# A change to a kernel

A Trainium2 kernel in raw Bass. Each change is traced through the code before it is run; then its result is given, and at the end why.

## The inputs

From the reference program:

~~~python
kernel_name = 'mk_vit_tower_d1_tok_img1024_r4_8afc2c'
~~~

The reference program's inputs, by name, type and shape:

~~~text
x: float32 [64, 3, 96, 96]
L0_tok_ln1_w: float32 [768]
L0_tok_ln1_b: float32 [768]
L0_tok_lin_w: float32 [768, 256]
L0_tok_lin_b: float32 [256]
L0_tok_ln2_w: float32 [256]
L0_tok_ln2_b: float32 [256]
L0_tok_pos_embedding: float32 [1, 37, 256]
L0_tok_cls_token: float32 [1, 1, 256]
L0_attn_Wq: float32 [256, 256]
L0_attn_bq: float32 [256]
L0_attn_Wk: float32 [256, 256]
L0_attn_bk: float32 [256]
L0_attn_Wv: float32 [256, 256]
L0_attn_bv: float32 [256]
L0_attn_Wo: float32 [256, 256]
L0_attn_bo: float32 [256]
L0_ffn_Wg: float32 [256, 1024]
L0_ffn_bg: float32 [1024]
L0_ffn_Wu: float32 [256, 1024]
L0_ffn_bu: float32 [1024]
L0_ffn_Wd: float32 [1024, 256]
L0_ffn_bd: float32 [256]
L0_ffn_Wq: float32 [256, 512]
L0_ffn_keys: float32 [4, 64, 2, 64]
L0_ffn_down_embed: float32 [1024, 256]
L0_ffn_up_embed: float32 [1024, 256]
~~~

## The kernel

This version passes the check below. Parts that the changes do not touch are left out, as marked.

~~~python
from contextlib import ExitStack
import concourse.bass as bass
from concourse import mybir
F32 = mybir.dt.float32
BF16 = mybir.dt.bfloat16
ALU = mybir.AluOpType
ACT = mybir.ActivationFunctionType
AX = mybir.AxisListType.X
B, CH, IMG, P = 64, 3, 96, 16
NP_ = (IMG // P) ** 2
S = NP_ + 1
PD = P * P * CH
D = 256
H, DK = 16, 16
G = 3
R = G * S
C = R + 1
NA = -(-B // G)
KP = PD // 128
KD = D // 128
HC = H // KD
HB = H // 4
N = B * S
NB = -(-N // 128)
F = 1024
KF = F // 128
PH, NK, RET = 4, 64, 64
NE = 1024
XR = NE // NK
T8 = 8
EPS = 1e-5
BIG = 65536.0
def late(t, n):
    return not isinstance(t, int) or t >= n
def steps(engine, body, n, ahead, behind):
    first = -ahead
    lo = 4
    hi = n - ahead
    hi -= (hi - lo) % 2
    for t in range(first, lo):
        body(t // 2, t % 2, lambda k, t=t: 0 <= t + k < n)
    with engine.Fori(lo // 2, hi // 2) as j:
        for u in (0, 1):
            body(j, u, lambda k: True)
    for t in range(hi, n + behind):
        body(t // 2, t % 2, lambda k, t=t: 0 <= t + k < n)
def tile_at(j, u, k):
    q = u + k
    return 2 * j + q, j + q // 2, q % 2
def vit_tower(nc, I, out, h1_dram):
    with ExitStack() as ctx:
        def sb(name, shape, dt=F32):
            return ctx.enter_context(nc.sbuf_tensor(name, shape, dt))
        def sem(name):
            return ctx.enter_context(nc.semaphore(name))
        ident = sb("ident", [128, 128])
        nident = sb("nident", [C, C])
        headmask = sb("headmask", [128, HC])
# ... lines 59 to 66 left out
        wq = sb("wq", [128, KD, D])
        wk = sb("wk", [128, KD, D])
        wv = sb("wv", [128, KD, D])
        wo = sb("wo", [128, KD, D])
        bq = sb("bq", [128, KD])
        bk = sb("bk", [128, KD])
# ... lines 73 to 75 left out
        mask_b = sb("mask_b", [4, 2 * C + 2 * HB * C], BF16)
        sum_lhs = sb("sum_lhs", [C + 4, C], BF16)
# ... lines 78 to 98 left out
        rep_ready = sem("rep_ready")
# ... lines 100 to 105 left out
        with ExitStack() as ca:
            def sa(name, shape, dt=F32):
                return ca.enter_context(nc.sbuf_tensor(name, shape, dt))
            def pa(name, shape):
                return ca.enter_context(nc.psum_tensor(name, shape, F32))
# ... lines 111 to 128 left out
            qT = sa("qT", [128, KD, C])
            kT = sa("kT", [128, KD, C])
            qTb = sa("qTb", [128, KD, C], BF16)
            q_exp = sa("q_exp", [128, KD, HC, C])
            k_exp = sa("k_exp", [128, KD, HC, C], BF16)
            v_aug = sa("v_aug", [C, 2, H, DK + 1])
            mx = sa("mx", [C, H])
# ... lines 136 to 146 left out
            x_loaded = [ctx.enter_context(nc.semaphore(f"x_loaded{u}")) for u in (0, 1)]
            st1_ready = sem("st1_ready")
            mv1_ready = sem("mv1_ready")
            st2_ready = sem("st2_ready")
            mv2_ready = sem("mv2_ready")
            st3_ready = sem("st3_ready")
            mv3_ready = sem("mv3_ready")
            ve_ready = [ctx.enter_context(nc.semaphore(f"ve_ready{k}")) for k in range(3)]
# ... lines 155 to 161 left out
            y_ready = sem("y_ready")
# ... lines 163 to 166 left out
            hn_ready = sem("hn_ready")
            hnT_ps = sem("hnT_ps")
            hnT_ready = sem("hnT_ready")
            qk_ps = sem("qk_ps")
            v_ps = sem("v_ps")
            qk_ready = sem("qk_ready")
            qb_ready = sem("qb_ready")
            kexp_ready = sem("kexp_ready")
            qexp_ready = sem("qexp_ready")
            v_ready = sem("v_ready")
            s_ps = sem("s_ps")
            max_ready = sem("max_ready")
            diag_ready = sem("diag_ready")
            st_ps = sem("st_ps")
# ... lines 181 to 215 left out
            def _(sp):
                def load_x(t, j, u):
                    if late(t, 2):
                        sp.wait_ge(xn_ready, t - 1)
                    sp.dma_start(xin[:, u, :], I["x"][t, :, :]).then_inc(x_loaded[u], 16)
# ... lines 221 to 228 left out
                def body(j, u, has):
                    if has(4):
                        load_x(*tile_at(j, u, 4))
                    if has(-1):
                        store(*tile_at(j, u, -1))
# ... lines 234 to 239 left out
                for r in range(H // HB):
                    sp.dma_start(diag[C:C + 4, r * HB:(r + 1) * HB, :],
                                 mask_b[:, 2 * C + HB * C:2 * C + 2 * HB * C]
                                 .rearrange("p (a b) -> p a b", a=HB)).then_inc(mask_moved, 16)
                sp.wait_ge(const_c, 1)
                sp.dma_start(sum_lhs[C:C + 4, :], mask_b[:, C:2 * C]).then_inc(mask_moved, 16)
                steps(sp, body, NA, 4, 1)
                for u in (0, 1):
                    sp.wait_ge(h1_stored[u], 16 * ((NA + 1 - u) // 2))
            @block.gpsimd
            def _(pool):
                pool.memset(ln2_w[:, :], 0.0).then_inc(pos_zero, 1)
                pool.memset(pos_add[:, :], 0.0).then_inc(pos_zero, 1)
                pool.memset(pos[:, :], 0.0).then_inc(pos_zero, 1)
                pool.memset(sum_lhs[:, :], 1.0).then_inc(const_c, 1)
                pool.memset(eps[:, :], EPS).then_inc(const_f, 1)
                pool.memset(mhalf[:, :], -0.5).then_inc(const_f, 1)
                pool.wait_ge(const_f, 2)
                pool.wait_ge(w_a, n_loads_a)
                def make_rstd(k, t, var, dst):
                    pool.tensor_tensor(ve[:, k, :], var, eps[0:C, :], ALU.add).then_inc(ve_ready[k], 1)
                    pool.wait_ge(ve_ready[k], t + 1)
                    return pool.tensor_tensor(dst, ve[:, k, :], mhalf[0:C, :], ALU.pow)
                def body(j, u, has):
                    if has(1):
                        t, _, u1 = tile_at(j, u, 1)
                        pool.wait_ge(mv2_ready, t + 1)
                        make_rstd(1, t, mv2[:, u1, 1:2], rstd[:, 1, u1:u1 + 1]).then_inc(rstd2_ready, 1)
                    if has(3):
                        t, _, u3 = tile_at(j, u, 3)
                        pool.wait_ge(mv1_ready, t + 1)
                        make_rstd(0, t, mv1[:, u3, 1:2], rstd[:, 0, u3:u3 + 1]).then_inc(rstd1_ready, 1)
                    if has(1):
                        t, _, u1 = tile_at(j, u, 1)
                        pool.wait_ge(mv3_ready, t + 1)
                        make_rstd(2, t, mv3[:, u1, 1:2], rstd[:, 2, u1:u1 + 1]).then_inc(rstd3_ready, 1)
                    if has(0):
                        t = tile_at(j, u, 0)[0]
                        pool.wait_ge(max_ready, t + 1)
                        pool.tensor_tensor(diag[0:C, :, :],
                                           nident[:, :].unsqueeze(1).to_broadcast([C, H, C]),
                                           mx[:, :].unsqueeze(2).to_broadcast([C, H, C]),
                                           ALU.mult).then_inc(diag_ready, 1)
                    if has(1):
                        t, _, u1 = tile_at(j, u, 1)
                        pool.wait_ge(h_ready, t + 1)
                        if late(t, 2):
                            pool.wait_ge(h1_ready, t - 1)
                        pool.tensor_tensor(hb[:, u1, :], h[:, u1, :], bo[:, :], ALU.add).then_inc(hb_ready, 1)
                steps(pool, body, NA, 3, 1)
            @block.vector
            def _(dve):
                dve.wait_ge(w_a, n_loads_a)
                dve.tensor_copy(mask_b[:, :], mask_f[:, :]).then_inc(mask_ready, 1)
                dve.tensor_copy(ln1_b_rep[:, :, :],
                                ln1_b[:, :].unsqueeze(2).to_broadcast([128, KP, C])).then_inc(rep_ready, 1)
                dve.memset(v_aug[:, :, :, :], 1.0).then_inc(rep_ready, 1)
                dve.wait_ge(bias_ps, 1)
                dve.tensor_tensor(lin_bias[:, :], ps_l[0:C, 0:D], lin_bias[:, :], ALU.add).then_inc(rep_ready, 1)
                dve.tensor_tensor(lin_w[:, :, :], lin_w[:, :, :],
                                  ln1_w[:, :].unsqueeze(2).to_broadcast([128, KP, D]),
                                  ALU.mult).then_inc(fold_ready, 1)
                dve.wait_ge(w_b, n_loads_rows)
                dve.tensor_tensor(pos_add[:, :], pos_add[:, :], pos[:, :], ALU.add).then_inc(pos_ready, 1)
                dve.wait_ge(pos_ready, 1)
                dve.wait_ge(rep_ready, 3)
                def normalise(t, j, u):
                    dve.wait_ge(pv_ps, t + 1)
                    pv = ps_o[0:C, 0:H * (DK + 1)].rearrange("p (h d) -> p h d", h=H)
                    dve.reciprocal(rden[:, :], pv[:, :, DK]).then_inc(rden_ready, 1)
                    dve.wait_ge(rden_ready, t + 1)
                    dve.tensor_tensor(o[:, :].rearrange("p (h d) -> p h d", h=H), pv[:, :, 0:DK],
                                      rden[:, :].unsqueeze(2).to_broadcast([C, H, DK]),
                                      ALU.mult).then_inc(o_ready, 1)
                def row_max(t, j, u):
                    dve.wait_ge(s_ps, t + 1)
                    dve.tensor_reduce(mx[:, :], ps_s[0:C, :, 0:HB * C].rearrange("p b (h k) -> p b h k", h=HB),
                                      AX, ALU.max).then_inc(max_ready, 1)
                def residual(t, j, u):
                    dve.wait_ge(wo_ps, t + 1)
                    dve.wait_ge(hb_ready, t + 1)
                    if late(t, 2):
                        dve.wait_ge(h1_stored[u], 16 * j)
                    dve.tensor_tensor(h1[:, u, :], ps_o[0:C, 0:D], hb[:, u, :], ALU.add).then_inc(h1_ready, 1)
                def stats1(t, j, u):
                    dve.wait_ge(x_loaded[u], 16 * (j + 1))
                    dve.bn_stats(st1[:, u, 0:6], xin[:, u, 0:PD // 2])
                    if late(t, 3):
                        dve.wait_ge(st2_ready, t - 1)
                    dve.bn_stats(st1[:, u, 6:12], xin[:, u, PD // 2:PD]).then_inc(st1_ready, 1)
                def aggregate(ready, mv, st, done, t, u):
                    if isinstance(t, int):
                        dve.wait_ge(ready, t + 1)
                    dve.bn_aggr(mv[:, u, :], st[:, u, :]).then_inc(done, 1)
                def norm1(t, j, u):
                    dve.wait_ge(rstd1_ready, t + 1)
                    if late(t, 2):
                        dve.wait_ge(xT_ps, t - 1)
                        dve.wait_ge(st3_ready, t - 1)
                    dve.tensor_scalar(xn[:, u, :], xin[:, u, :], mv1[:, u, 0:1], rstd[:, 0, u:u + 1],
                                      ALU.subtract, ALU.mult).then_inc(xn_ready, 1)
                def embed(t, j, u):
                    dve.wait_ge(lin_ps, t + 1)
                    dve.tensor_tensor(y[:, :], ps_l[0:C, 0:D], lin_bias[:, :], ALU.add).then_inc(y_ready, 1)
                    dve.wait_ge(y_ready, t + 1)
                    dve.bn_stats(st2[:, u, :], y[:, :]).then_inc(st2_ready, 1)
                def layer_norm2(t, j, u):
                    if not isinstance(t, int):
                        dve.wait_ge(st1_ready, t + 3)
                    dve.wait_ge(rstd2_ready, t + 1)
                    dve.tensor_scalar(yn[:, :], y[:, :], mv2[:, u, 0:1], rstd[:, 1, u:u + 1],
                                      ALU.subtract, ALU.mult).then_inc(yn_ready, 1)
                def tokens(t, j, u):
                    dve.wait_ge(yn_ready, t + 1)
                    dve.tensor_tensor(yw[:, :], yn[:, :], ln2_w[:, :], ALU.mult).then_inc(yw_ready, 1)
                    dve.wait_ge(yw_ready, t + 1)
                    dve.tensor_tensor(h[:, u, :], yw[:, :], pos_add[:, :], ALU.add).then_inc(h_ready, 1)
                    dve.wait_ge(h_ready, t + 1)
                    dve.bn_stats(st3[:, u, :], h[:, u, :]).then_inc(st3_ready, 1)
                def norm3(t, j, u):
                    dve.wait_ge(rstd3_ready, t + 1)
                    dve.tensor_scalar(hn[:, :], h[:, u, :], mv3[:, u, 0:1], rstd[:, 2, u:u + 1],
                                      ALU.subtract, ALU.mult).then_inc(hn_ready, 1)
                def expand(t, j, u):
                    mask = headmask[:, :].unsqueeze(2).to_broadcast([128, HC, C])
                    dve.wait_ge(v_ps, t + 1)
                    dve.tensor_tensor(v_aug[:, u, :, 0:DK], ps_l[0:C, 0:D].rearrange("p (h d) -> p h d", h=H),
                                      bv[:, :].rearrange("p (h d) -> p h d", h=H), ALU.add).then_inc(v_ready, 1)
                    dve.wait_ge(qk_ready, t + 1)
                    for c in range(KD):
                        i = dve.tensor_tensor(k_exp[:, c, :, :], kT[:, c, :].unsqueeze(1).to_broadcast([128, HC, C]),
                                              mask, ALU.mult)
                    i.then_inc(kexp_ready, 1)
                    for c in range(KD):
                        i = dve.tensor_tensor(q_exp[:, c, :, :], qT[:, c, :].unsqueeze(1).to_broadcast([128, HC, C]),
                                              mask, ALU.mult)
                    i.then_inc(qexp_ready, 1)
                def body(j, u, has):
                    t1, u1 = tile_at(j, u, 1)[::2]
                    t3, u3 = tile_at(j, u, 3)[::2]
                    if has(1):
                        embed(*tile_at(j, u, 1))
                    if has(3):
                        stats1(*tile_at(j, u, 3))
                    if has(1):
                        aggregate(st2_ready, mv2, st2, mv2_ready, t1, u1)
                    if has(-1):
                        normalise(*tile_at(j, u, -1))
                    if has(1):
                        layer_norm2(*tile_at(j, u, 1))
                    if has(3):
                        aggregate(st1_ready, mv1, st1, mv1_ready, t3, u3)
                    if has(1):
                        tokens(*tile_at(j, u, 1))
                    if has(3):
                        norm1(*tile_at(j, u, 3))
                    if has(1):
                        aggregate(st3_ready, mv3, st3, mv3_ready, t1, u1)
                    if has(0):
                        row_max(*tile_at(j, u, 0))
                    if has(1):
                        norm3(*tile_at(j, u, 1))
                    if has(-1):
                        residual(*tile_at(j, u, -1))
                    if has(1):
                        expand(*tile_at(j, u, 1))
                steps(dve, body, NA, 3, 1)
            @block.scalar
            def _(act):
                def copy_xT(t, j, u):
                    act.wait_ge(xT_ps, t + 1)
                    if late(t, 1):
                        act.wait_ge(lin_ps, t)
                    act.activation(xT[:, 0:4, :], ps_x[:, 0:4 * C].rearrange("p (k c) -> p k c", k=4), ACT.Copy)
                    act.activation(xT[:, 4:KP, :], ps_y[:, 0:2 * C].rearrange("p (k c) -> p k c", k=2),
                                   ACT.Copy).then_inc(xT_ready, 1)
                def copy_oT(t, j, u):
                    act.wait_ge(oT_ps, t + 1)
                    act.activation(oT[:, :, :], ps_o[:, 0:KD * C].rearrange("p (k c) -> p k c", k=KD),
                                   ACT.Copy).then_inc(oT_ready, 1)
                def copy_hnT(t, j, u):
                    act.wait_ge(hnT_ps, t + 1)
                    act.activation(hnT[:, :, :], ps_y[:, 0:KD * C].rearrange("p (k c) -> p k c", k=KD),
                                   ACT.Copy).then_inc(hnT_ready, 1)
                def exp_scores(t, j, u):
                    act.wait_ge(st_ps, t + 1)
                    for b in range(4):
                        i = act.activation(pT[:, b * HB:(b + 1) * HB, :],
                                           ps_s[0:C, b, 0:HB * C].rearrange("p (h q) -> p h q", h=HB),
                                           ACT.Exp, scale=float(DK) ** -0.5)
                    i.then_inc(p_ready, 1)
                def copy_qk(t, j, u):
                    act.wait_ge(qk_ps, t + 1)
                    if late(t, 1):
                        act.wait_ge(qexp_ready, t)
                    for c in range(KD):
                        act.activation(kT[:, c, :], ps_x[:, (KD + c) * C:(KD + c + 1) * C], ACT.Identity,
                                       bias=bk[:, c:c + 1])
                    for c in range(KD):
                        i = act.activation(qT[:, c, :], ps_x[:, c * C:(c + 1) * C], ACT.Identity,
                                           bias=bq[:, c:c + 1])
                    i.then_inc(qk_ready, 1)
                    act.wait_ge(qk_ready, t + 1)
                    act.activation(qTb[:, :, :], qT[:, :, :], ACT.Copy).then_inc(qb_ready, 1)
                def body(j, u, has):
                    if has(-1):
                        copy_oT(*tile_at(j, u, -1))
                    if has(2):
                        copy_xT(*tile_at(j, u, 2))
                    if has(1):
                        copy_hnT(*tile_at(j, u, 1))
                    if has(0):
                        exp_scores(*tile_at(j, u, 0))
                    if has(1):
                        copy_qk(*tile_at(j, u, 1))
# ... lines 455 to 460 left out
            def _(pe):
                pe.wait_ge(w_a, n_loads_a)
                pe.wait_ge(rep_ready, 1)
                for k in range(KP):
                    i = pe.matmul(ps_l[0:C, 0:D], ln1_b_rep[:, k, :], lin_w[:, k, :], start=k == 0, stop=k == KP - 1)
                i.then_inc(bias_ps, 1)
                pe.wait_ge(mask_moved, 16 * (H // HB + 1))
                def transpose_x(t, j, u):
                    pe.wait_ge(xn_ready, t + 1)
# ... lines 470 to 475 left out
                def transpose_o(t, j, u):
                    pe.wait_ge(o_ready, t + 1)
                    for k in range(KD):
                        i = pe.transpose(ps_o[:, k * C:(k + 1) * C], o[:, k * 128:(k + 1) * 128], ident[0:C, 0:C])
                    i.then_inc(oT_ps, 1)
                def scores_for_max(t, j, u):
                    pe.wait_ge(kexp_ready, t + 1)
                    pe.wait_ge(qb_ready, t + 1)
                    if late(t, 1):
                        pe.wait_ge(p_ready, t)
                    for b in range(4):
                        c, s0 = b // 2, (b % 2) * HB
                        pe.matmul(ps_s[0:C, b, 0:HB * C], qTb[:, c, :], k_exp[:, c, s0:s0 + HB, :],
                                  start=True, stop=False)
                        i = pe.matmul(ps_s[0:C, b, 0:HB * C], mask_b[:, 0:C], mask_b[:, 2 * C:2 * C + HB * C],
                                      start=False, stop=True)
                    i.then_inc(s_ps, 1)
                def project_o(t, j, u):
                    pe.wait_ge(oT_ready, t + 1)
                    for k in range(KD):
                        i = pe.matmul(ps_o[0:C, 0:D], oT[:, k, :], wo[:, k, :], start=k == 0, stop=k == KD - 1)
                    i.then_inc(wo_ps, 1)
                def scores(t, j, u):
                    pe.wait_ge(qexp_ready, t + 1)
                    pe.wait_ge(max_ready, t + 1)
                    for b in range(4):
                        c, s0 = b // 2, (b % 2) * HB
                        pe.matmul(ps_s[0:C, b, 0:HB * C], kT[:, c, :], q_exp[:, c, s0:s0 + HB, :],
                                  start=True, stop=False)
                def transpose_hn(t, j, u, has_next):
                    if has_next:
                        pe.wait_ge(xT_ready, t + 2)
                    pe.wait_ge(hn_ready, t + 1)
                    for k in range(KD):
                        i = pe.transpose(ps_y[:, k * C:(k + 1) * C], hn[:, k * 128:(k + 1) * 128], ident[0:C, 0:C])
                    i.then_inc(hnT_ps, 1)
                def shift(t, j, u):
                    pe.wait_ge(diag_ready, t + 1)
                    for b in range(4):
                        i = pe.matmul(ps_s[0:C, b, 0:HB * C], sum_lhs[:, :], diag[:, b * HB:(b + 1) * HB, :],
                                      start=False, stop=True)
                    i.then_inc(st_ps, 1)
                def project_qkv(t, j, u):
                    pe.wait_ge(hnT_ready, t + 1)
                    for k in range(KD):
                        i = pe.matmul(ps_l[0:C, 0:D], hnT[:, k, :], wv[:, k, :], start=k == 0, stop=k == KD - 1)
                    i.then_inc(v_ps, 1)
                    for w, at in ((wk, KD), (wq, 0)):
                        for m in range(KD):
                            for k in range(KD):
                                i = pe.matmul(ps_x[:, (at + m) * C:(at + m + 1) * C],
                                              w[:, k, m * 128:(m + 1) * 128], hnT[:, k, :],
                                              start=k == 0, stop=k == KD - 1)
                    i.then_inc(qk_ps, 1)
                def linear(t, k):
                    if k == 0:
                        pe.wait_ge(xT_ready, t + 1)
                        if late(t, 1):
                            pe.wait_ge(v_ready, t)
                        else:
                            pe.wait_ge(fold_ready, 1)
                    i = pe.matmul(ps_l[0:C, 0:D], xT[:, k, :], lin_w[:, k, :], start=k == 0, stop=k == KP - 1)
                    if k == KP - 1:
                        i.then_inc(lin_ps, 1)
                def weighted_values(t, u, n):
                    if n == 0:
                        pe.wait_ge(p_ready, t + 1)
                        pe.wait_ge(v_ready, t + 1)
                        if late(t, 1):
                            pe.wait_ge(h1_ready, t)
                    i = pe.matmul(ps_o[0:C, n * (DK + 1):(n + 1) * (DK + 1)], pT[:, n, :],
                                  v_aug[:, u, n, :], start=True, stop=True)
                    if n == H - 1:
                        i.then_inc(pv_ps, 1)
                def body(j, u, has):
                    if has(0):
                        scores_for_max(*tile_at(j, u, 0))
                    if has(-1):
                        transpose_o(*tile_at(j, u, -1))
                    if has(2):
                        transpose_x(*tile_at(j, u, 2))
                    if has(-1):
                        project_o(*tile_at(j, u, -1))
                    if has(0):
                        scores(*tile_at(j, u, 0))
                    if has(1):
                        transpose_hn(*tile_at(j, u, 1), has(2))
                    if has(0):
                        shift(*tile_at(j, u, 0))
                    if has(1):
                        project_qkv(*tile_at(j, u, 1))
                    t0, t2 = tile_at(j, u, 0)[0], tile_at(j, u, 2)[0]
                    n = 0
                    for k in range(KP):
                        if has(2):
                            linear(t2, k)
                        m = 2 if k < 3 else 3
                        while has(0) and (n < H if k == KP - 1 else m):
                            weighted_values(t0, u, n)
                            n += 1
                            m -= 1
                steps(pe, body, NA, 3, 1)
        with ExitStack() as cb:
            def sbb(name, shape, dt=F32):
                return cb.enter_context(nc.sbuf_tensor(name, shape, dt))
            def pb(name, shape):
                return cb.enter_context(nc.psum_tensor(name, shape, F32))
# ... lines 583 to 628 left out
            q = {n: cb.enter_context(nc.semaphore("b_" + n)) for n in names}
# ... lines 630 to 632 left out
            def rows_at(t):
                return N - 128 if isinstance(t, int) and t == NB - 1 else t * 128
            @block.sync
            def _(sp):
                def load_h(t, j, u):
                    if late(t, 2):
                        sp.wait_ge(q["hf_ready"], t - 1)
                        sp.wait_ge(q["hxb_ready"], t - 1)
                    sp.dma_start(hx[:, u, :], h1_dram[bass.ds(rows_at(t), 128), :]).then_inc(h_loaded[u], 16)
                def store(t, j, u):
                    sp.wait_ge(q["res_ready"], t + 1)
                    new = N - (NB - 1) * 128 if isinstance(t, int) and t == NB - 1 else 128
                    sp.dma_start(out[bass.ds(rows_at(t) + 128 - new, new), :],
                                 res[128 - new:128, u, :]).then_inc(stored[u], 16)
                def body(j, u, has):
                    if has(2):
                        load_h(*tile_at(j, u, 2))
                    if has(-1):
                        store(*tile_at(j, u, -1))
# ... lines 652 to 654 left out
            @block.gpsimd
            def _(pool):
                def body(j, u, has):
                    if has(1):
                        t, tj, tu = tile_at(j, u, 1)
                        pool.wait_ge(q["mvf_ready"], t + 1)
                        pool.tensor_tensor(vef[:, :], mvf[:, tu, 1:2], eps[:, :], ALU.add).then_inc(q["vef_ready"], 1)
                        pool.wait_ge(q["vef_ready"], t + 1)
                        pool.tensor_tensor(rstdf[:, tu:tu + 1], vef[:, :], mhalf[:, :],
                                           ALU.pow).then_inc(q["rstdf_ready"], 1)
                        if late(t, 2):
                            pool.wait_ge(q["res_ready"], t - 1)
                        pool.tensor_tensor(hxb[:, tu, :], hx[:, tu, :], bd[:, :], ALU.add).then_inc(q["hxb_ready"], 1)
                steps(pool, body, NB, 2, 1)
            @block.vector
            def _(dve):
                dve.tensor_scalar(bg_half[:, :], bg[:, :], 0.5, None, ALU.mult).then_inc(q["w2_ready"], 1)
                dve.wait_ge(q["simw_ps"], 1)
                dve.tensor_copy(simw[:, :, :], ps_g[:, :, :]).then_inc(q["simw_ready"], 1)
                def stats(t, j, u):
                    dve.wait_ge(h_loaded[u], 16 * (j + 1))
                    dve.bn_stats(stf[:, u, :], hx[:, u, :]).then_inc(q["stf_ready"], 1)
                def aggregate(t, j, u):
                    if isinstance(t, int):
                        dve.wait_ge(q["stf_ready"], t + 1)
                    dve.bn_aggr(mvf[:, u, :], stf[:, u, :]).then_inc(q["mvf_ready"], 1)
                def norm(t, j, u):
                    dve.wait_ge(q["rstdf_ready"], t + 1)
                    if late(t, 1):
                        dve.wait_ge(q["hfT_ps"], t)
                    dve.tensor_scalar(hf[:, :], hx[:, u, :], mvf[:, u, 0:1], rstdf[:, u:u + 1],
                                      ALU.subtract, ALU.mult).then_inc(q["hf_ready"], 1)
                def expert_silu(t, j, u):
                    if not isinstance(t, int):
# ... lines 689 to 693 left out
                    dve.scalar_tensor_tensor(silu2[:, :], de_t[:, :], 1.0, ps_e[:, :, :].rearrange("p a b -> p (a b)"),
                                             ALU.add, ALU.mult).then_inc(q["silu_ready"], 1)
                def top_keys(t, j, u):
                    for p in range(2):
                        for n in range(PH):
                            i = dve.max(top[:, p, n, :], sims[:, u, p, n, :])
                    i.then_inc(q["top_ready"], 1)
# ... lines 701 to 706 left out
                def best_pairs(t, j, u):
                    for n in range(PH):
                        i = dve.max(best[:, n, :], grid[:, n, :, :].rearrange("p a b -> p (a b)"))
                    i.then_inc(q["best_ready"], 1)
                def relative(t, j, u):
                    dve.wait_ge(q["best_ready"], t + 1)
                    dve.tensor_scalar(neg_m[:, :], best[:, :, 0], -1.0, None, ALU.mult).then_inc(q["negm_ready"], 1)
                    dve.tensor_tensor(rel[:, :, :], best[:, :, :],
                                      best[:, :, 0:1].to_broadcast([128, PH, T8]),
                                      ALU.subtract).then_inc(q["rel_ready"], 1)
                def normaliser(t, j, u):
                    dve.wait_ge(q["erel_ready"], t + 1)
                    dve.tensor_reduce(zsum[:, :], erel[:, :, :], AX, ALU.add).then_inc(q["z_ready"], 1)
                    dve.wait_ge(q["z_ready"], t + 1)
                    dve.reciprocal(rz[:, :], zsum[:, :]).then_inc(q["rz_ready"], 1)
# ... lines 722 to 728 left out
                def pick(t, j, u, n):
                    dve.wait_ge(q["epair_ready"], PH * t + n + 1)
                    dve.scalar_tensor_tensor(pair[:, n, :, :].rearrange("p a b -> p (a b)"),
                                             pair[:, n, :, :].rearrange("p a b -> p (a b)"), best[:, n, T8 - 1:T8],
                                             epair[:, n, :, :].rearrange("p a b -> p (a b)"),
                                             ALU.is_ge, ALU.mult, accum_out=picked[:, n:n + 1]).then_inc(q["picked_ready"], 1)
                def combine(t, j, u, n):
                    dve.wait_ge(q["picked_ready"], PH * t + n + 1)
                    flat = pair[:, n, :, :].rearrange("p a b -> p (a b)")
                    if n == 0:
                        dve.wait_ge(q["rz_ready"], t + 1)
                        dve.tensor_scalar(coef[:, 0, :], flat, rz[:, 0:1], None, ALU.mult).then_inc(q["coef_step"], 1)
                    else:
                        dve.wait_ge(q["coef_step"], PH * t + n)
                        dve.scalar_tensor_tensor(coef[:, n % 2, :], flat, rz[:, n:n + 1], coef[:, 1 - n % 2, :],
                                                 ALU.mult, ALU.add).then_inc(q["coef_step"], 1)
                def rest_of(t, j, u):
                    dve.wait_ge(q["picked_ready"], PH * t + PH)
# ... lines 747 to 760 left out
                def mlp_a(t, j, u):
                    dve.wait_ge(q["gate_t_ready"], t + 1)
                    dve.scalar_tensor_tensor(act_a[:, :, :], gate_t[:, u, :, :], 1.0, gate[:, u, :, :],
                                             ALU.add, ALU.mult).then_inc(q["act_ready"], 1)
# ... lines 765 to 777 left out
                def body(j, u, has):
                    now, nxt, prv = tile_at(j, u, 0), tile_at(j, u, 1), tile_at(j, u, -1)
                    if has(1):
                        stats(*nxt)
                    if has(0):
                        expert_silu(*now)
                    if has(1):
                        aggregate(*nxt)
                    if has(0):
                        top_keys(*now)
                    if has(1):
                        norm(*nxt)
                    if has(0):
                        pair_sums(*now, 0)
                        top_pairs(*now)
                        pair_sums(*now, 1)
                        pair_sums(*now, 2)
                        best_pairs(*now)
                        relative(*now)
                        pair_sums(*now, 3)
                        mlp_a(*now)
                    if has(-1):
                        result(*prv)
                    if has(0):
                        mlp_b(*now)
                        normaliser(*now)
                        pick(*now, 0)
                        pick(*now, 1)
                        combine(*now, 0)
                        pick(*now, 2)
                        combine(*now, 1)
                        pick(*now, 3)
                        combine(*now, 2)
                        rest_of(*now)
                        combine(*now, 3)
                        weights(*now)
# ... lines 814 to 857 left out
                def body(j, u, has):
                    now, nxt = tile_at(j, u, 0), tile_at(j, u, 1)
                    if has(1):
                        front(*nxt)
                    if has(0):
                        exps(*now)
                    if has(1):
                        expert_tanh(*nxt)
                        gate_up(*nxt)
                    if has(0):
                        copy_wT(*now)
# ... lines 869 to 928 left out
                def body(j, u, has):
                    now, nxt = tile_at(j, u, 0), tile_at(j, u, 1)
                    if has(1):
                        transpose_h(*nxt)
                        similarities(*nxt)
                        experts(*nxt)
                        gate_up(*nxt)
                    if has(0):
                        mlp_out(*now)
                        transpose_w(*now, has(1))
                        experts_out(*now)
                steps(pe, body, NB, 2, 1)
_WEIGHTS = None
def kernel(**inputs):
# ... lines 943 to 946 left out
    def rows(w):
        return np.ascontiguousarray(w.reshape(-1, 128, w.shape[1]).transpose(1, 0, 2))
    def cols(b):
        return np.ascontiguousarray(b.reshape(-1, 128).T)
# ... lines 951 to 963 left out
    mask = np.concatenate([
        np.concatenate([ones, image_q]), np.concatenate([ones, image]),
        np.tile(np.concatenate([far, near_k]), (1, HB)), np.tile(np.concatenate([far, near_q]), (1, HB)),
# ... lines 967 to 989 left out
    args = {k[3:]: nc.dram_tensor(k, v.shape, F32, kind="ExternalInput").ap() for k, v in feeds.items()}
    out = nc.dram_tensor("out", (N, D), F32, kind="ExternalOutput").ap()
    h1_dram = nc.dram_tensor("h1_dram", (N, D), F32, kind="Internal").ap()
# ... lines 993 to 996 left out
~~~

## The check

Each version is built for the chip and then run in the instruction-level simulator with its race detector on. The run must end, and the outputs must be finite and agree with the reference within bounds. A version can fail by a data race, a semaphore race, a deadlock, NaN or inf, wrong values, a read of memory that it has not written, or a refusal by the build. The simulator fills memory that was never written with NaN and refuses most reads of bytes that still belong to an earlier tile. The race detector takes semaphore waits and drains, with what follows from them, as order. Queue order serves between TensorE's matmuls and transposes, except in the row-tile case below; on another engine it does not order a compute instruction's write after an earlier compute instruction's read, whatever the distance. It also counts as data races, when nothing orders them, two engines on one PSUM bank and 32-partition quadrant, reads included; two matmuls from different row tiles of one tiling mode into one bank and quadrant; and two Pool instructions in which different Q7 cores both read or both write the same 16 partitions, the cores being counted from each operand's start partition. A wait on an engine's compute instruction covers its earlier compute instructions. Most reads of SBUF or PSUM bytes last written under another tensor's name are refused, padding included.

## Change 1, to the kernel above

~~~diff
--- before.py
+++ after.py
@@ -129,6 +129,8 @@
             qT = sa("qT", [128, KD, C])
             kT = sa("kT", [128, KD, C])
             qTb = sa("qTb", [128, KD, C], BF16)
+            kTb = sa("kTb", [128, KD, C], BF16)
+            headmask_b = sa("headmask_b", [128, HC, C], BF16)
             q_exp = sa("q_exp", [128, KD, HC, C])
             k_exp = sa("k_exp", [128, KD, HC, C], BF16)
             v_aug = sa("v_aug", [C, 2, H, DK + 1])
@@ -167,7 +169,9 @@
             hn_ready = sem("hn_ready")
             hnT_ps = sem("hnT_ps")
             hnT_ready = sem("hnT_ready")
-            qk_ps = sem("qk_ps")
+            k_ps = sem("k_ps")
+            q_ps = sem("q_ps")
+            kb_ready = sem("kb_ready")
             v_ps = sem("v_ps")
             qk_ready = sem("qk_ready")
             qb_ready = sem("qb_ready")
@@ -265,6 +269,15 @@
                         t, _, u1 = tile_at(j, u, 1)
                         pool.wait_ge(mv2_ready, t + 1)
                         make_rstd(1, t, mv2[:, u1, 1:2], rstd[:, 1, u1:u1 + 1]).then_inc(rstd2_ready, 1)
+                    if has(0):
+                        t = tile_at(j, u, 0)[0]
+                        for half in (0, 1):
+                            heads = slice(half * H // 2, (half + 1) * H // 2)
+                            pool.wait_ge(max_ready, 4 * t + 2 * half + 2)
+                            pool.tensor_tensor(diag[0:C, heads, :],
+                                               nident[:, :].unsqueeze(1).to_broadcast([C, H // 2, C]),
+                                               mx[:, heads].unsqueeze(2).to_broadcast([C, H // 2, C]),
+                                               ALU.mult).then_inc(diag_ready, 1)
                     if has(3):
                         t, _, u3 = tile_at(j, u, 3)
                         pool.wait_ge(mv1_ready, t + 1)
@@ -273,13 +286,6 @@
                         t, _, u1 = tile_at(j, u, 1)
                         pool.wait_ge(mv3_ready, t + 1)
                         make_rstd(2, t, mv3[:, u1, 1:2], rstd[:, 2, u1:u1 + 1]).then_inc(rstd3_ready, 1)
-                    if has(0):
-                        t = tile_at(j, u, 0)[0]
-                        pool.wait_ge(max_ready, t + 1)
-                        pool.tensor_tensor(diag[0:C, :, :],
-                                           nident[:, :].unsqueeze(1).to_broadcast([C, H, C]),
-                                           mx[:, :].unsqueeze(2).to_broadcast([C, H, C]),
-                                           ALU.mult).then_inc(diag_ready, 1)
                     if has(1):
                         t, _, u1 = tile_at(j, u, 1)
                         pool.wait_ge(h_ready, t + 1)
@@ -302,40 +308,47 @@
                 dve.wait_ge(w_b, n_loads_rows)
                 dve.tensor_tensor(pos_add[:, :], pos_add[:, :], pos[:, :], ALU.add).then_inc(pos_ready, 1)
                 dve.wait_ge(pos_ready, 1)
-                dve.wait_ge(rep_ready, 3)
-                def normalise(t, j, u):
+                dve.tensor_copy(headmask_b[:, :, :],
+                                headmask[:, :].unsqueeze(2).to_broadcast([128, HC, C])).then_inc(rep_ready, 1)
+                dve.wait_ge(rep_ready, 4)
+                def aggregate(ready, mv, st, done, t, u):
+                    if isinstance(t, int):
+                        dve.wait_ge(ready, t + 1)
+                    dve.bn_aggr(mv[:, u, :], st[:, u, :]).then_inc(done, 1)
+                def normaliser(t, j, u):
+                    if not isinstance(t, int):
+                        dve.wait_ge(st2_ready, t + 3)
                     dve.wait_ge(pv_ps, t + 1)
                     pv = ps_o[0:C, 0:H * (DK + 1)].rearrange("p (h d) -> p h d", h=H)
                     dve.reciprocal(rden[:, :], pv[:, :, DK]).then_inc(rden_ready, 1)
+                def normalise(t, j, u):
                     dve.wait_ge(rden_ready, t + 1)
+                    pv = ps_o[0:C, 0:H * (DK + 1)].rearrange("p (h d) -> p h d", h=H)
                     dve.tensor_tensor(o[:, :].rearrange("p (h d) -> p h d", h=H), pv[:, :, 0:DK],
                                       rden[:, :].unsqueeze(2).to_broadcast([C, H, DK]),
                                       ALU.mult).then_inc(o_ready, 1)
                 def row_max(t, j, u):
-                    dve.wait_ge(s_ps, t + 1)
-                    dve.tensor_reduce(mx[:, :], ps_s[0:C, :, 0:HB * C].rearrange("p b (h k) -> p b h k", h=HB),
-                                      AX, ALU.max).then_inc(max_ready, 1)
+                    for b in range(4):
+                        dve.wait_ge(s_ps, 4 * t + b + 1)
+                        dve.tensor_reduce(mx[:, b * HB:(b + 1) * HB],
+                                          ps_s[0:C, b, 0:HB * C].rearrange("p (h k) -> p h k", h=HB),
+                                          AX, ALU.max).then_inc(max_ready, 1)
                 def residual(t, j, u):
                     dve.wait_ge(wo_ps, t + 1)
                     dve.wait_ge(hb_ready, t + 1)
                     if late(t, 2):
                         dve.wait_ge(h1_stored[u], 16 * j)
+                    if not isinstance(t, int):
+                        dve.wait_ge(st3_ready, t + 3)
                     dve.tensor_tensor(h1[:, u, :], ps_o[0:C, 0:D], hb[:, u, :], ALU.add).then_inc(h1_ready, 1)
                 def stats1(t, j, u):
                     dve.wait_ge(x_loaded[u], 16 * (j + 1))
                     dve.bn_stats(st1[:, u, 0:6], xin[:, u, 0:PD // 2])
-                    if late(t, 3):
-                        dve.wait_ge(st2_ready, t - 1)
                     dve.bn_stats(st1[:, u, 6:12], xin[:, u, PD // 2:PD]).then_inc(st1_ready, 1)
-                def aggregate(ready, mv, st, done, t, u):
-                    if isinstance(t, int):
-                        dve.wait_ge(ready, t + 1)
-                    dve.bn_aggr(mv[:, u, :], st[:, u, :]).then_inc(done, 1)
                 def norm1(t, j, u):
                     dve.wait_ge(rstd1_ready, t + 1)
                     if late(t, 2):
                         dve.wait_ge(xT_ps, t - 1)
-                        dve.wait_ge(st3_ready, t - 1)
                     dve.tensor_scalar(xn[:, u, :], xin[:, u, :], mv1[:, u, 0:1], rstd[:, 0, u:u + 1],
                                       ALU.subtract, ALU.mult).then_inc(xn_ready, 1)
                 def embed(t, j, u):
@@ -344,14 +357,15 @@
                     dve.wait_ge(y_ready, t + 1)
                     dve.bn_stats(st2[:, u, :], y[:, :]).then_inc(st2_ready, 1)
                 def layer_norm2(t, j, u):
-                    if not isinstance(t, int):
-                        dve.wait_ge(st1_ready, t + 3)
                     dve.wait_ge(rstd2_ready, t + 1)
                     dve.tensor_scalar(yn[:, :], y[:, :], mv2[:, u, 0:1], rstd[:, 1, u:u + 1],
                                       ALU.subtract, ALU.mult).then_inc(yn_ready, 1)
-                def tokens(t, j, u):
+                def weigh(t, j, u):
+                    if not isinstance(t, int):
+                        dve.wait_ge(st1_ready, t + 3)
                     dve.wait_ge(yn_ready, t + 1)
                     dve.tensor_tensor(yw[:, :], yn[:, :], ln2_w[:, :], ALU.mult).then_inc(yw_ready, 1)
+                def tokens(t, j, u):
                     dve.wait_ge(yw_ready, t + 1)
                     dve.tensor_tensor(h[:, u, :], yw[:, :], pos_add[:, :], ALU.add).then_inc(h_ready, 1)
                     dve.wait_ge(h_ready, t + 1)
@@ -360,48 +374,57 @@
                     dve.wait_ge(rstd3_ready, t + 1)
                     dve.tensor_scalar(hn[:, :], h[:, u, :], mv3[:, u, 0:1], rstd[:, 2, u:u + 1],
                                       ALU.subtract, ALU.mult).then_inc(hn_ready, 1)
+                def copy_hnT(t, j, u):
+                    dve.wait_ge(hnT_ps, t + 1)
+                    dve.tensor_copy(hnT[:, :, :],
+                                    ps_y[:, 0:KD * C].rearrange("p (k c) -> p k c", k=KD)).then_inc(hnT_ready, 1)
                 def expand(t, j, u):
-                    mask = headmask[:, :].unsqueeze(2).to_broadcast([128, HC, C])
                     dve.wait_ge(v_ps, t + 1)
-                    dve.tensor_tensor(v_aug[:, u, :, 0:DK], ps_l[0:C, 0:D].rearrange("p (h d) -> p h d", h=H),
+                    dve.tensor_tensor(v_aug[:, u, :, 0:DK],
+                                      ps_l[0:C, 0:D].rearrange("p (h d) -> p h d", h=H),
                                       bv[:, :].rearrange("p (h d) -> p h d", h=H), ALU.add).then_inc(v_ready, 1)
+                    dve.wait_ge(kb_ready, t + 1)
+                    for c in range(KD):
+                        i = dve.tensor_tensor(k_exp[:, c, :, :], kTb[:, c, :].unsqueeze(1).to_broadcast([128, HC, C]),
+                                              headmask_b[:, :, :], ALU.mult)
+                    i.then_inc(kexp_ready, 1)
                     dve.wait_ge(qk_ready, t + 1)
                     for c in range(KD):
-                        i = dve.tensor_tensor(k_exp[:, c, :, :], kT[:, c, :].unsqueeze(1).to_broadcast([128, HC, C]),
-                                              mask, ALU.mult)
-                    i.then_inc(kexp_ready, 1)
-                    for c in range(KD):
                         i = dve.tensor_tensor(q_exp[:, c, :, :], qT[:, c, :].unsqueeze(1).to_broadcast([128, HC, C]),
-                                              mask, ALU.mult)
+                                              headmask[:, :].unsqueeze(2).to_broadcast([128, HC, C]), ALU.mult)
                     i.then_inc(qexp_ready, 1)
                 def body(j, u, has):
                     t1, u1 = tile_at(j, u, 1)[::2]
                     t3, u3 = tile_at(j, u, 3)[::2]
                     if has(1):
                         embed(*tile_at(j, u, 1))
-                    if has(3):
-                        stats1(*tile_at(j, u, 3))
+                    if has(-1):
+                        normaliser(*tile_at(j, u, -1))
                     if has(1):
                         aggregate(st2_ready, mv2, st2, mv2_ready, t1, u1)
                     if has(-1):
                         normalise(*tile_at(j, u, -1))
+                    if has(0):
+                        row_max(*tile_at(j, u, 0))
                     if has(1):
                         layer_norm2(*tile_at(j, u, 1))
                     if has(3):
+                        stats1(*tile_at(j, u, 3))
+                    if has(1):
+                        weigh(*tile_at(j, u, 1))
+                    if has(3):
                         aggregate(st1_ready, mv1, st1, mv1_ready, t3, u3)
                     if has(1):
                         tokens(*tile_at(j, u, 1))
+                    if has(-1):
+                        residual(*tile_at(j, u, -1))
+                    if has(1):
+                        aggregate(st3_ready, mv3, st3, mv3_ready, t1, u1)
                     if has(3):
                         norm1(*tile_at(j, u, 3))
                     if has(1):
-                        aggregate(st3_ready, mv3, st3, mv3_ready, t1, u1)
-                    if has(0):
-                        row_max(*tile_at(j, u, 0))
-                    if has(1):
                         norm3(*tile_at(j, u, 1))
-                    if has(-1):
-                        residual(*tile_at(j, u, -1))
-                    if has(1):
+                        copy_hnT(*tile_at(j, u, 1))
                         expand(*tile_at(j, u, 1))
                 steps(dve, body, NA, 3, 1)
             @block.scalar
@@ -417,26 +440,27 @@
                     act.wait_ge(oT_ps, t + 1)
                     act.activation(oT[:, :, :], ps_o[:, 0:KD * C].rearrange("p (k c) -> p k c", k=KD),
                                    ACT.Copy).then_inc(oT_ready, 1)
-                def copy_hnT(t, j, u):
-                    act.wait_ge(hnT_ps, t + 1)
-                    act.activation(hnT[:, :, :], ps_y[:, 0:KD * C].rearrange("p (k c) -> p k c", k=KD),
-                                   ACT.Copy).then_inc(hnT_ready, 1)
                 def exp_scores(t, j, u):
-                    act.wait_ge(st_ps, t + 1)
                     for b in range(4):
+                        act.wait_ge(st_ps, 4 * t + b + 1)
                         i = act.activation(pT[:, b * HB:(b + 1) * HB, :],
                                            ps_s[0:C, b, 0:HB * C].rearrange("p (h q) -> p h q", h=HB),
                                            ACT.Exp, scale=float(DK) ** -0.5)
                     i.then_inc(p_ready, 1)
                 def copy_qk(t, j, u):
-                    act.wait_ge(qk_ps, t + 1)
+                    act.wait_ge(k_ps, t + 1)
                     if late(t, 1):
                         act.wait_ge(qexp_ready, t)
                     for c in range(KD):
-                        act.activation(kT[:, c, :], ps_x[:, (KD + c) * C:(KD + c + 1) * C], ACT.Identity,
+                        i = act.activation(kTb[:, c, :], ps_x[:, c * C:(c + 1) * C], ACT.Identity,
+                                           bias=bk[:, c:c + 1])
+                    i.then_inc(kb_ready, 1)
+                    for c in range(KD):
+                        act.activation(kT[:, c, :], ps_x[:, c * C:(c + 1) * C], ACT.Identity,
                                        bias=bk[:, c:c + 1])
+                    act.wait_ge(q_ps, t + 1)
                     for c in range(KD):
-                        i = act.activation(qT[:, c, :], ps_x[:, c * C:(c + 1) * C], ACT.Identity,
+                        i = act.activation(qT[:, c, :], ps_y[:, c * C:(c + 1) * C], ACT.Identity,
                                            bias=bq[:, c:c + 1])
                     i.then_inc(qk_ready, 1)
                     act.wait_ge(qk_ready, t + 1)
@@ -446,8 +470,6 @@
                         copy_oT(*tile_at(j, u, -1))
                     if has(2):
                         copy_xT(*tile_at(j, u, 2))
-                    if has(1):
-                        copy_hnT(*tile_at(j, u, 1))
                     if has(0):
                         exp_scores(*tile_at(j, u, 0))
                     if has(1):
@@ -487,9 +509,8 @@
                         c, s0 = b // 2, (b % 2) * HB
                         pe.matmul(ps_s[0:C, b, 0:HB * C], qTb[:, c, :], k_exp[:, c, s0:s0 + HB, :],
                                   start=True, stop=False)
-                        i = pe.matmul(ps_s[0:C, b, 0:HB * C], mask_b[:, 0:C], mask_b[:, 2 * C:2 * C + HB * C],
-                                      start=False, stop=True)
-                    i.then_inc(s_ps, 1)
+                        pe.matmul(ps_s[0:C, b, 0:HB * C], mask_b[:, 0:C], mask_b[:, 2 * C:2 * C + HB * C],
+                                  start=False, stop=True).then_inc(s_ps, 1)
                 def project_o(t, j, u):
                     pe.wait_ge(oT_ready, t + 1)
                     for k in range(KD):
@@ -497,9 +518,9 @@
                     i.then_inc(wo_ps, 1)
                 def scores(t, j, u):
                     pe.wait_ge(qexp_ready, t + 1)
-                    pe.wait_ge(max_ready, t + 1)
                     for b in range(4):
                         c, s0 = b // 2, (b % 2) * HB
+                        pe.wait_ge(max_ready, 4 * t + b + 1)
                         pe.matmul(ps_s[0:C, b, 0:HB * C], kT[:, c, :], q_exp[:, c, s0:s0 + HB, :],
                                   start=True, stop=False)
                 def transpose_hn(t, j, u, has_next):
@@ -510,23 +531,23 @@
                         i = pe.transpose(ps_y[:, k * C:(k + 1) * C], hn[:, k * 128:(k + 1) * 128], ident[0:C, 0:C])
                     i.then_inc(hnT_ps, 1)
                 def shift(t, j, u):
-                    pe.wait_ge(diag_ready, t + 1)
                     for b in range(4):
-                        i = pe.matmul(ps_s[0:C, b, 0:HB * C], sum_lhs[:, :], diag[:, b * HB:(b + 1) * HB, :],
-                                      start=False, stop=True)
-                    i.then_inc(st_ps, 1)
+                        if b % 2 == 0:
+                            pe.wait_ge(diag_ready, 2 * t + b // 2 + 1)
+                        pe.matmul(ps_s[0:C, b, 0:HB * C], sum_lhs[:, :], diag[:, b * HB:(b + 1) * HB, :],
+                                  start=False, stop=True).then_inc(st_ps, 1)
                 def project_qkv(t, j, u):
                     pe.wait_ge(hnT_ready, t + 1)
                     for k in range(KD):
                         i = pe.matmul(ps_l[0:C, 0:D], hnT[:, k, :], wv[:, k, :], start=k == 0, stop=k == KD - 1)
                     i.then_inc(v_ps, 1)
-                    for w, at in ((wk, KD), (wq, 0)):
+                    for w, ps, done in ((wk, ps_x, k_ps), (wq, ps_y, q_ps)):
                         for m in range(KD):
                             for k in range(KD):
-                                i = pe.matmul(ps_x[:, (at + m) * C:(at + m + 1) * C],
+                                i = pe.matmul(ps[:, m * C:(m + 1) * C],
                                               w[:, k, m * 128:(m + 1) * 128], hnT[:, k, :],
                                               start=k == 0, stop=k == KD - 1)
-                    i.then_inc(qk_ps, 1)
+                        i.then_inc(done, 1)
                 def linear(t, k):
                     if k == 0:
                         pe.wait_ge(xT_ready, t + 1)
@@ -558,22 +579,18 @@
                         project_o(*tile_at(j, u, -1))
                     if has(0):
                         scores(*tile_at(j, u, 0))
+                        shift(*tile_at(j, u, 0))
                     if has(1):
                         transpose_hn(*tile_at(j, u, 1), has(2))
-                    if has(0):
-                        shift(*tile_at(j, u, 0))
+                    t0, t2 = tile_at(j, u, 0)[0], tile_at(j, u, 2)[0]
                     if has(1):
                         project_qkv(*tile_at(j, u, 1))
-                    t0, t2 = tile_at(j, u, 0)[0], tile_at(j, u, 2)[0]
-                    n = 0
                     for k in range(KP):
                         if has(2):
                             linear(t2, k)
-                        m = 2 if k < 3 else 3
-                        while has(0) and (n < H if k == KP - 1 else m):
-                            weighted_values(t0, u, n)
-                            n += 1
-                            m -= 1
+                        if has(0):
+                            for n in range(k * H // KP, (k + 1) * H // KP):
+                                weighted_values(t0, u, n)
                 steps(pe, body, NA, 3, 1)
         with ExitStack() as cb:
             def sbb(name, shape, dt=F32):
~~~

### Trace

1. Hunks in order.
 - New SBUF `kTb` and `headmask_b`, both bf16.
 - `qk_ps` becomes `k_ps` and `q_ps`; `kb_ready` is new.
 - Pool: `diag` is built in two halves, placed before the rstd1 work, with `diag_ready` rising 2 per tile.
 - DVE setup: a `headmask_b` copy, and `rep_ready` waited to 4.
 - DVE functions: `normaliser` split from `normalise`, `row_max` per bank (`max_ready` 4 per tile), `weigh` split from `tokens`, `copy_hnT` moved here from ACT, k expanded from `kTb`, body reordered, three waits relocated.
 - ACT: `exp_scores` waits per bank; `copy_qk` writes `kTb` and `kT` from `ps_x`, and `qT` from `ps_y`.
 - PE: `s_ps` and `st_ps` rise 4 per tile, q is projected into `ps_y`, `shift` precedes `transpose_hn`, and `weighted_values` is redistributed.

2. Constants: C=112, HC=8, HB=4, KD=2, KP=6, NA=22. New SBUF per partition is 2·112·2=448 plus 8·112·2=1792 bytes, which is small. `slice(half * H // 2, ...)` gives 0:8 and 8:16, so the broadcasts `[C, 8, C]` match. Every new operand starts at partition 0. `copy_hnT` has one PSUM input on DVE, which is legal, and Pool touches only SBUF.

3. Are the new names initialised? `headmask_b` is written after DVE has waited `w_a` and `w_b`, and `dve.wait_ge(rep_ready, 4)` counts ln1_b_rep, v_aug, lin_bias, headmask_b: four. The load of `headmask` is in left-out lines. PE waits `rep_ready` 1, still met only by the first copy. `kTb` is written by ACT before `kb_ready`, and `expand` waits `kb_ready, t + 1`.

4. Per-bank counts. For t=0, `s_ps` reaches 1..4 and `row_max` waits 1..4. `scores` waits `max_ready` 1..4 and Pool waits 2 and 4. For t=5 the Pool waits are 22 and 24, against DVE's 21..24. `shift` waits `diag_ready` 11 at b=0 and 12 at b=2. ACT waits `st_ps` 21..24. For t=21 the last values are 88, 88, 44 and 88. Each semaphore has one incrementing engine, and the counts agree.

5. Can two engines meet in one bank of `ps_s`? While DVE reads bank b, PE can be writing a later mask sum in b+1, a different bank. `scores` writes bank b only after `max_ready` 4t+b+1. ACT reads bank b after its own `st_ps`, while `shift` works on b+1. The next `scores_for_max` waits `p_ready, t`, which covers all four exponentials. No shared bank arises.

6. `ps_y` now has three uses. `transpose_x(t+2)` writes it and ACT copies it out; `transpose_hn` waits `xT_ready, t + 2` in its own t. DVE copies hn out and `project_qkv` waits `hnT_ready` before q goes in. ACT reads q after `q_ps`. The next overwrite is `transpose_x` of the next body, and just before it `scores_for_max` waits `qb_ready`, raised by an ACT instruction later than the q reads. At body -1, q(0) is projected; body 0 waits `qb_ready` 1 before `transpose_x(2)`. In the last bodies `transpose_x` is absent. The left-out part of `transpose_x` is not needed for this.

7. `ps_x` holds k in columns 0..223, and both ACT copies read those columns after `k_ps`. The same `qb_ready` wait guards the reuse. While ACT reads k, PE writes q in `ps_y`, another bank.

8. DVE own-engine order, steady body t: are the aggregates covered without explicit waits?
 - `embed(t+1)` brings `st2_ready` to t+2. `normaliser(t-1)` waits (t-1)+3 = t+2, then the st2 aggregate runs.
 - `stats1(t+3)` brings `st1_ready` to t+4. `weigh(t+1)` waits t+4 before the st1 aggregate.
 - `tokens(t+1)` brings `st3_ready` to t+2. `residual(t-1)` waits t+2 before the st3 aggregate.

 The removed waits in `stats1`, `norm1` and `layer_norm2` thus have replacements. In unrolled bodies `aggregate` waits itself.

9. DVE writes after reads.
 - `rden`: the wait on `st1_ready` in body t-1 covers `normalise(t-2)`. In tail body 22 there is no such wait, but body 21's `residual(20)` waits `wo_ps` 21, behind `transpose_o(20)`, which waited `o_ready` 21.
 - `y`: the read in `layer_norm2` is covered by `yn_ready`. `yn` is covered by `yw_ready`, and `yw` by `h_ready`.
 - `h[u1]`: Pool's old `hb` read precedes the rstd2 instruction whose `rstd2_ready` DVE has waited on.
 - `mv` and `st` slots are two bodies apart, with rstd waits between.

10. Does `hnT`, now written by DVE, overtake PE's q projection of the previous tile? `expand(t)` waited `qk_ready, t + 1`, and ACT raised it after `q_ps`, so PE had finished. `hn` is free because `copy_hnT(t)` waited `hnT_ps`. `xn` keeps its `xT_ps` wait.

11. Expanded operands. `k_exp(t+1)` follows `s_ps` 4t+4, waited in `row_max`. `q_exp(t+1)` follows `hnT_ps` t+2, and PE issues that transpose after `scores(t)` and `shift(t)`; the wait covers both. ACT writes `kTb`, `kT` and `qT` after `qexp_ready, t`, which covers DVE's reads, and `k_ps` covers PE's read of `kT`. PE's `scores` sees `kT` through `qexp_ready`, behind DVE's wait on `qk_ready`.

12. `mx` and `diag` have single buffers. `row_max(t+1)` waits on PE instructions issued after `shift(t)`, which waited both halves of Pool, so Pool's reads of `mx` are done. Pool's next `diag` write waits `max_ready` behind that same PE work. On Pool, `ve[:, k, :]` reuse is ordered through DVE's rstd waits before the next aggregate.

13. Deadlock, body t. DVE: embed, normaliser, mv2, normalise, row_max. Pool: rstd2(t+1) needs only mv2, then diag(t) needs `row_max(t)`. PE reaches `scores_for_max(t)` with inputs from body t-1. `transpose_o` needs `normalise`, earlier than `row_max` on DVE. `transpose_x(t+2)` needs `norm1(t+2)` of body t-1. `layer_norm2` needs rstd2, ahead of diag. `residual(t-1)` needs `project_o(t-1)`, which PE runs before `scores`, and hb(t-1), two Pool bodies back. `norm1(t+3)` needs rstd1, whose mv1 is earlier. `norm3` needs rstd3, whose mv3 is earlier; Pool reaches it past diag. `copy_hnT` needs `transpose_hn` after `shift`, and `shift` needs no later DVE work. `kb_ready` needs ACT past `exp_scores(t)`, which needs only `shift(t)`. No cycle closes. In the prologue, body -1 runs rstd2(0), rstd1(2), rstd3(0), matching DVE's order.

14. `weighted_values`: k·16//6 gives 0,2,5,8,10,13,16, so n runs 0..15 once; n=0 waits and n=15 raises `pv_ps`. `v_aug[:, u]` reuse is behind `pv_ps` in `normaliser`. `ps_o` reuse still waits `h1_ready, t`.

15. Values: is k rounded differently? Before, fp32 k times a mask was written as bf16; now k is rounded to bf16, then multiplied by the mask. With a 0/1 mask that is the same number, and it feeds only the maximum that shifts the exponent. The exact scores keep fp32 `kT` and `q_exp`. Accumulation flags in `ps_y` start each m group after the former is complete, so cleared bits harm nothing.

16. Weighing: no fault found. The riskiest new access is q in `ps_y` against the next `transpose_x`, closed by `pe.wait_ge(qb_ready, t + 1)`. Next is DVE's overwrite of `hnT`, closed by `dve.wait_ge(qk_ready, t + 1)`. What remains is the left-out code: the load of `headmask` and any stray use of a removed name. The forecast is a pass.

Verdict before the run: it passes the check (chance of passing: 86 in 100).

### Result

The version passed the check.

## Why change 1 passed

A near version failed with a data race:

~~~text
PsumBankConflict: PSUM bank conflict (core 0): Activation READ(ps_x) and the earlier PE WRITE(ps_x) both use PSUM bank 0, partitions 0-31, and nothing orders them: the earlier instruction is PE instruction #38 and engine Activation is only synchronized with PE instructions through #34.
Prior Instruction I-1329 :  PE Matmult out=[dt.float32@ps_x_set+112:[[512, 128], [1, 112]]] in=[dt.float32@hnT_set+112:[[224, 128], [1, 112]], dt.float32@wq_set+384:[[512, 128], [1, 128]]] start_tensor_calc=False stop_tensor_calc=True tile_size=(128, 128) tile_position=(0, 0)  update:S[q_ps]++1
[cut]
~~~

From that version to this one (the hunks that bear on the fault; one other is left out):

~~~diff
--- before.py
+++ after.py
@@ -382,5 +382,5 @@
                     dve.wait_ge(v_ps, t + 1)
                     dve.tensor_tensor(v_aug[:, u, :, 0:DK],
-                                      ps_y[0:C, KD * C:KD * C + D].rearrange("p (h d) -> p h d", h=H),
+                                      ps_l[0:C, 0:D].rearrange("p (h d) -> p h d", h=H),
                                       bv[:, :].rearrange("p (h d) -> p h d", h=H), ALU.add).then_inc(v_ready, 1)
                     dve.wait_ge(kb_ready, t + 1)
@@ -453,13 +453,13 @@
                         act.wait_ge(qexp_ready, t)
                     for c in range(KD):
-                        i = act.activation(kTb[:, c, :], ps_x[:, (KD + c) * C:(KD + c + 1) * C], ACT.Identity,
+                        i = act.activation(kTb[:, c, :], ps_x[:, c * C:(c + 1) * C], ACT.Identity,
                                            bias=bk[:, c:c + 1])
                     i.then_inc(kb_ready, 1)
                     for c in range(KD):
-                        act.activation(kT[:, c, :], ps_x[:, (KD + c) * C:(KD + c + 1) * C], ACT.Identity,
+                        act.activation(kT[:, c, :], ps_x[:, c * C:(c + 1) * C], ACT.Identity,
                                        bias=bk[:, c:c + 1])
                     act.wait_ge(q_ps, t + 1)
                     for c in range(KD):
-                        i = act.activation(qT[:, c, :], ps_x[:, c * C:(c + 1) * C], ACT.Identity,
+                        i = act.activation(qT[:, c, :], ps_y[:, c * C:(c + 1) * C], ACT.Identity,
                                            bias=bq[:, c:c + 1])
                     i.then_inc(qk_ready, 1)
@@ -540,11 +540,10 @@
                     pe.wait_ge(hnT_ready, t + 1)
                     for k in range(KD):
-                        i = pe.matmul(ps_y[0:C, KD * C:KD * C + D], hnT[:, k, :], wv[:, k, :],
-                                      start=k == 0, stop=k == KD - 1)
+                        i = pe.matmul(ps_l[0:C, 0:D], hnT[:, k, :], wv[:, k, :], start=k == 0, stop=k == KD - 1)
                     i.then_inc(v_ps, 1)
-                    for w, at, done in ((wk, KD, k_ps), (wq, 0, q_ps)):
+                    for w, ps, done in ((wk, ps_x, k_ps), (wq, ps_y, q_ps)):
                         for m in range(KD):
                             for k in range(KD):
-                                i = pe.matmul(ps_x[:, (at + m) * C:(at + m + 1) * C],
+                                i = pe.matmul(ps[:, m * C:(m + 1) * C],
                                               w[:, k, m * 128:(m + 1) * 128], hnT[:, k, :],
                                               start=k == 0, stop=k == KD - 1)
@@ -554,5 +553,5 @@
                         pe.wait_ge(xT_ready, t + 1)
                         if late(t, 1):
-                            pe.wait_ge(y_ready, t)
+                            pe.wait_ge(v_ready, t)
                         else:
                             pe.wait_ge(fold_ready, 1)
~~~

The easiest place to break is the early start on k. ACT now waits only `act.wait_ge(k_ps, t + 1)` and reads k while PE still computes q. What keeps it right is `for w, ps, done in ((wk, ps_x, k_ps), (wq, ps_y, q_ps))`: q goes to another PSUM tensor, and ACT reads it from `ps_y` after `q_ps`.

The near version put both in `ps_x`, k at column 224 and q at 0. Its message pairs an Activation read of `ps_x` with PE #38, the `wq` matmul at `ps_x_set+112` that updates `q_ps`. ACT was ordered only through #34. q takes four matmuls, so #34 is likely the last k matmul. The reader is likely a `kTb` or `kT` activation; its line is cut. Disjoint columns do not help, because the rule, from the check's text and the PSUM skill page, counts bank and quadrant. The older kernel was protected by a single `qk_ps` raised after q.

Since q now occupies `ps_y`, v moves from there to `ps_l`, so that DVE's read of v does not share a bank with the q matmuls. `linear` then waits `v_ready, t` before reusing `ps_l`. The next `transpose_x` is held by `pe.wait_ge(qb_ready, t + 1)`.

On a chip. No chip run of this version is shown, and a pass in the simulator leaves that open.

The trace in hindsight. The forecast was right. Step 7 decided it: "PE writes q in `ps_y`, another bank"; step 6 added the `qb_ready` guard on reuse. One part of step 9 is incomplete: it names tail body 22 as the only exception for `rden`, but bodies 19 to 21 have no tile t+3, so they have no wait on `st1_ready` either. The writes of `rden` in bodies 20 and 21 are still ordered, because the `st3_ready` wait in `aggregate` of the body before each comes after `normalise`. Recounted: 22 tiles, last semaphore values 88, 88, 44, 88, and the split 0,2,5,8,10,13,16. Steps 5 and 7 rested on left-out declarations for the banks of `ps_s` and `ps_y`, and step 3 on the left-out load of `headmask`; the pass settles these for the simulator. The trace never followed `ps_l`. It closes: v(t+1) is written after `hnT_ready`, behind `embed`'s read, and `linear(t+2)` waits `v_ready` at t+2.

To carry over. When one completion semaphore is split so that a reader starts while PE computes the rest, check that the remaining matmuls write another PSUM bank or 32-partition quadrant than the one being read, and that the next writer of each bank and quadrant still waits for the last reader.
